# A change to a kernel

A Trainium2 kernel in Tile. Each change is traced through the code before it is run; then its result is given, and at the end why.

## The inputs

From the reference program:

~~~python
kernel_name = 'mk_conv_preact_d2_conv_nhwc192_392c75'
~~~

The reference program's inputs, by name, type and shape:

~~~text
x: float32 [8, 64, 64, 192]
L0_conv_in_proj_w: float32 [768, 192]
L0_conv_conv_w: float32 [384, 1, 3, 3]
L0_conv_conv_b: float32 [384]
L0_conv_x_proj_weight: float32 [2, 44, 384]
L0_conv_dt_projs_weight: float32 [2, 384, 12]
L0_conv_dt_projs_bias: float32 [2, 384]
L0_conv_A_logs: float32 [768, 16]
L0_conv_Ds: float32 [768]
L0_conv_ln_w: float32 [384]
L0_conv_ln_b: float32 [384]
L0_conv_out_proj_w: float32 [192, 384]
L1_conv_in_proj_w: float32 [768, 192]
L1_conv_conv_w: float32 [384, 1, 3, 3]
L1_conv_conv_b: float32 [384]
L1_conv_x_proj_weight: float32 [4, 128, 384]
L1_conv_dt_projs_weight: float32 [4, 384, 96]
L1_conv_dt_projs_bias: float32 [4, 384]
L1_conv_A_logs: float32 [1536, 16]
L1_conv_Ds: float32 [1536]
L1_conv_ln_gamma: float32 [384]
L1_conv_ln_beta: float32 [384]
L1_conv_out_proj_w: float32 [192, 384]
~~~

## The kernel

This version passes the check below.

~~~python
from contextlib import ExitStack
import concourse.bass as bass
import concourse.tile as tile
from concourse import mybir
from concourse.bass import ds
from concourse.masks import make_identity
from concourse._compat import with_exitstack
F32 = mybir.dt.float32
AF = mybir.ActivationFunctionType
ALU = mybir.AluOpType
PSUM = bass.MemoryType.PSUM
DRAM = bass.MemoryType.DRAM
P = 128
B = 8
H = 64
W = 64
L = H * W
C = 192
CP = 96
CT = 2
D = 384
DT = 3
NS = 16
T = 512
NCH = L // T
RB = T // W
GN_EPS = 1e-5
LN_EPS = 1e-5
L0_DIRS = [(False, False), (False, True)]
L1_DIRS = [(False, False), (True, False), (False, True), (True, True)]
def vss_layer(tc, name, x_src, x_dst, w, dirs, rank, gate, consts):
    nc = tc.nc
    ident, grp, mean_w, eps_gn, eps_ln = consts
    K = len(dirs)
    R = rank + 2 * NS
    with ExitStack() as ctx:
        wp = ctx.enter_context(tc.tile_pool(name=f"{name}_w", bufs=1))
        w_in = wp.tile([CP, CT, 2 * D], F32, name="w_in")
        nc.sync.dma_start(out=w_in, in_=w["in_proj"].rearrange("(t p) e -> p t e", p=CP))
        w_x = wp.tile([P, DT, K, R], F32, name="w_x")
        for k in range(K):
            nc.scalar.dma_start(
                out=w_x[:, :, k, :], in_=w["x_proj"][k].rearrange("(t p) r -> p t r", p=P)
            )
        w_dt = wp.tile([rank, K, D], F32, name="w_dt")
        nc.sync.dma_start(out=w_dt, in_=w["dt_w"].rearrange("k r d -> r k d"))
        w_out = wp.tile([P, DT, C], F32, name="w_out")
        nc.scalar.dma_start(out=w_out, in_=w["out_proj"].rearrange("(t p) c -> p t c", p=P))
        cw = wp.tile([P, DT, 9], F32, name="cw")
        nc.sync.dma_start(out=cw, in_=w["conv_w"])
        cb = wp.tile([P, DT], F32, name="cb")
        nc.sync.dma_start(out=cb, in_=w["conv_b"])
        dtb = wp.tile([P, K, DT], F32, name="dtb")
        nc.sync.dma_start(out=dtb, in_=w["dt_b"])
        lnw = wp.tile([P, DT], F32, name="lnw")
        nc.sync.dma_start(out=lnw, in_=w["ln_w"])
        lnb = wp.tile([P, DT], F32, name="lnb")
        nc.sync.dma_start(out=lnb, in_=w["ln_b"])
        dsk = wp.tile([P, K, DT], F32, name="dsk")
        nc.sync.dma_start(out=dsk, in_=w["Ds"])
        a_neg = wp.tile([P, K, DT, NS], F32, name="a_neg")
        nc.sync.dma_start(out=a_neg, in_=w["A_logs"])
        a_flat = a_neg.rearrange("p k t n -> p (k t n)")
        nc.scalar.activation(a_flat, a_flat, AF.Exp)
        nc.vector.tensor_scalar_mul(a_flat, a_flat, -1.0)
        dsum = wp.tile([P, DT], F32, name="dsum")
        nc.vector.tensor_add(dsum, dsk[:, 0, :], dsk[:, 1, :])
        for k in range(2, K):
            nc.vector.tensor_add(dsum, dsum, dsk[:, k, :])
        big = ctx.enter_context(tc.tile_pool(name=f"{name}_big", bufs=1))
        with tc.For_i(0, B, 1) as b:
            xb = x_src[ds(b, 1)].rearrange("o (t p) l -> p (o t) l", p=CP)
            ob = x_dst[ds(b, 1)].rearrange("o (t p) l -> p (o t) l", p=CP)
            xc = big.tile([P, DT, L], F32, name="xc")
            yacc = big.tile([P, DT, L], F32, name="yacc")
            gm = big.tile([CP, CT], F32, name="gm")
            grs = big.tile([CP, CT], F32, name="grs")
            st = big.tile([P, NS, DT], F32, name="st")
            with tc.tile_pool(name=f"{name}_a1", bufs=1) as a1, tc.tile_pool(
                name=f"{name}_a2", bufs=2
            ) as a2, tc.tile_pool(name=f"{name}_psa", bufs=3, space=PSUM) as psa, tc.tile_pool(
                name=f"{name}_psg", bufs=1, space=PSUM
            ) as psg:
                xt = a1.tile([CP, CT, L], F32, name="xt")
                for q in range(4):
                    eng = nc.sync if q % 2 == 0 else nc.scalar
                    eng.dma_start(
                        out=xt[:, :, q * (L // 4) : (q + 1) * (L // 4)],
                        in_=xb[:, :, q * (L // 4) : (q + 1) * (L // 4)],
                    )
                bst = a1.tile([CP, CT, NCH, 6], F32, name="bst")
                mv = a1.tile([CP, CT, 2], F32, name="mv")
                for c in range(NCH):
                    for t in range(CT):
                        nc.vector.bn_stats(bst[:, t, c, :], xt[:, t, c * T : (c + 1) * T])
                for t in range(CT):
                    nc.vector.bn_aggr(mv[:, t, :], bst[:, t, :, :].rearrange("p c s -> p (c s)"))
                pg = psg.tile([CP, CT], F32, name="pg")
                nc.tensor.matmul(pg, grp, mv[:, :, 0], start=True, stop=True)
                nc.vector.tensor_copy(gm, pg)
                dv = a1.tile([CP, CT], F32, name="dv")
                nc.vector.tensor_sub(dv, mv[:, :, 0], gm)
                nc.vector.tensor_mul(dv, dv, dv)
                nc.vector.tensor_add(dv, dv, mv[:, :, 1])
                pg2 = psg.tile([CP, CT], F32, name="pg2")
                nc.tensor.matmul(pg2, grp, dv, start=True, stop=True)
                gsd = a1.tile([CP, CT], F32, name="gsd")
                nc.scalar.activation(gsd, pg2, AF.Sqrt, bias=eps_gn[:CP])
                nc.vector.reciprocal(grs, gsd)
                for c in range(NCH):
                    for t in range(CT):
                        nc.vector.tensor_scalar(
                            xt[:, t, c * T : (c + 1) * T],
                            xt[:, t, c * T : (c + 1) * T],
                            gm[:, t : t + 1],
                            grs[:, t : t + 1],
                            ALU.subtract,
                            ALU.mult,
                        )
                for dt in range(DT):
                    pad = a2.tile([P, H + 2, W + 2], F32, name="pad")
                    nc.gpsimd.memset(pad[:, 0, :], 0.0)
                    nc.gpsimd.memset(pad[:, H + 1, :], 0.0)
                    nc.gpsimd.memset(pad[:, 1 : H + 1, 0:1], 0.0)
                    nc.gpsimd.memset(pad[:, 1 : H + 1, W + 1 : W + 2], 0.0)
                    diag = a2.tile([P, 9, P], F32, name="diag")
                    for s in range(9):
                        nc.gpsimd.tensor_scalar_mul(diag[:, s, :], ident, cw[:, dt, s : s + 1])
                    for c in range(NCH):
                        pi = psa.tile([P, T], F32, name="pi")
                        for t in range(CT):
                            nc.tensor.matmul(
                                pi,
                                w_in[:, t, dt * P : (dt + 1) * P],
                                xt[:, t, c * T : (c + 1) * T],
                                start=(t == 0),
                                stop=(t == CT - 1),
                            )
                        nc.vector.tensor_copy(
                            pad[:, 1 + c * RB : 1 + (c + 1) * RB, 1 : W + 1],
                            pi.rearrange("p (h w) -> p h w", w=W),
                        )
                    for c in range(NCH):
                        pc = psa.tile([P, T], F32, name="pc")
                        for s in range(9):
                            dy, dx = divmod(s, 3)
                            nc.tensor.matmul(
                                pc,
                                diag[:, s, :],
                                pad[:, c * RB + dy : (c + 1) * RB + dy, dx : dx + W],
                                start=(s == 0),
                                stop=(s == 8),
                            )
                        xcs = xc[:, dt, c * T : (c + 1) * T]
                        nc.scalar.activation(xcs, pc, AF.Silu, bias=cb[:, dt : dt + 1])
                        nc.gpsimd.tensor_scalar_mul(
                            yacc[:, dt, c * T : (c + 1) * T], xcs, dsum[:, dt : dt + 1]
                        )
            def part(tl, c, cols):
                if cols:
                    return tl.rearrange("p t (h w) -> p t w h", w=W)[:, :, c * RB : (c + 1) * RB, :]
                return tl.rearrange("p t (h w) -> p t h w", w=W)[:, :, c * RB : (c + 1) * RB, :]
            def split(tl):
                return tl.rearrange("p t (a b) -> p t a b", a=RB)
            with tc.tile_pool(name=f"{name}_b2", bufs=2) as b2, tc.tile_pool(
                name=f"{name}_b3", bufs=3
            ) as b3, tc.tile_pool(name=f"{name}_ps2", bufs=2, space=PSUM) as ps2, tc.tile_pool(
                name=f"{name}_ps1", bufs=1, space=PSUM
            ) as ps1:
                for k, (cols, rev) in enumerate(dirs):
                    order = range(NCH - 1, -1, -1) if rev else range(NCH)
                    last = 0 if rev else T - 1
                    for ci, c in enumerate(order):
                        xck = part(xc, c, cols)
                        pd = ps2.tile([P, T], F32, name="pd", tag="proj", bufs=1)
                        for dt in range(DT):
                            nc.tensor.matmul(
                                pd[:R],
                                w_x[:, dt, k, :],
                                xck[:, dt],
                                start=(dt == 0),
                                stop=(dt == DT - 1),
                            )
                        xdbl = b2.tile([R, T], F32, name="xdbl")
                        nc.scalar.copy(xdbl, pd[:R])
                        pos = b2.tile([P, DT, T], F32, name="pos", bufs=1)
                        ex = b2.tile([P, DT, T], F32, name="ex", tag="hc")
                        for dt in range(DT):
                            pt = ps2.tile([P, T], F32, name="pt", tag="proj", bufs=1)
                            nc.tensor.matmul(
                                pt,
                                w_dt[:, k, dt * P : (dt + 1) * P],
                                xdbl[:rank],
                                start=True,
                                stop=True,
                            )
                            bias = dtb[:, k, dt : dt + 1]
                            nc.scalar.activation(ex[:, dt], pt, AF.Abs, bias=bias)
                            nc.vector.tensor_scalar(pos[:, dt], pt, bias, 0.0, ALU.add, ALU.max)
                        nc.scalar.activation(ex, ex, AF.Exp, scale=-1.0)
                        delta = b2.tile([P, DT, T], F32, name="delta")
                        du = b2.tile([P, DT, T], F32, name="du")
                        nc.gpsimd.tensor_scalar_add(du, ex, 1.0)
                        nc.scalar.activation(delta, du, AF.Ln)
                        nc.vector.scalar_tensor_tensor(
                            du, du, 1.0, ex, ALU.subtract, ALU.subtract
                        )
                        nc.vector.tensor_sub(delta, delta, du)
                        nc.gpsimd.tensor_add(delta, delta, pos)
                        nc.gpsimd.tensor_mul(split(du), split(delta), xck)
                        py = ps1.tile([P, DT, T], F32, name="py")
                        for n in range(NS):
                            pb = ps2.tile([P, T], F32, name="pb", bufs=1)
                            rb = rank + n
                            nc.tensor.matmul(
                                pb,
                                ident[:R, rb : rb + 1].to_broadcast([R, P]),
                                xdbl,
                                start=True,
                                stop=True,
                            )
                            pcb = ps2.tile([P, T], F32, name="pcb", tag="proj", bufs=1)
                            rc = rank + NS + n
                            nc.tensor.matmul(
                                pcb,
                                ident[:R, rc : rc + 1].to_broadcast([R, P]),
                                xdbl,
                                start=True,
                                stop=True,
                            )
                            cs = b2.tile([P, T], F32, name="cs")
                            nc.scalar.copy(cs, pcb)
                            da = b2.tile([P, DT, T], F32, name="da")
                            for dt in range(DT):
                                nc.scalar.activation(
                                    da[:, dt],
                                    delta[:, dt],
                                    AF.Exp,
                                    scale=a_neg[:, k, dt, n : n + 1],
                                )
                            hb = b3.tile([P, DT, T], F32, name="hb")
                            xb_ = ps1.tile([P, DT, T], F32, name="xb_")
                            nc.vector.tensor_mul(
                                xb_, du, pb.unsqueeze(1).to_broadcast([P, DT, T])
                            )
                            for dt in range(DT):
                                h, a, v = hb[:, dt], da[:, dt], xb_[:, dt]
                                if rev:
                                    h, a, v = h[:, ::-1], a[:, ::-1], v[:, ::-1]
                                init = 0.0 if ci == 0 else st[:, n, dt : dt + 1]
                                nc.vector.tensor_tensor_scan(h, a, v, init, ALU.mult, ALU.add)
                            if ci < NCH - 1:
                                nc.gpsimd.tensor_copy(st[:, n, :], hb[:, :, last])
                            hc = b2.tile([P, DT, T], F32, name="hc", tag="hc")
                            nc.gpsimd.tensor_mul(hc, hb, cs.unsqueeze(1).to_broadcast([P, DT, T]))
                            for dt in range(DT):
                                nc.tensor.matmul(
                                    py[:, dt],
                                    ident,
                                    hc[:, dt],
                                    start=(n == 0),
                                    stop=(n == NS - 1),
                                )
                        yk = part(yacc, c, cols)
                        nc.vector.tensor_add(yk, yk, split(py))
            with tc.tile_pool(name=f"{name}_c2", bufs=2) as c2, tc.tile_pool(
                name=f"{name}_psz", bufs=2, space=PSUM
            ) as psz, tc.tile_pool(name=f"{name}_pso", bufs=1, space=PSUM) as pso:
                for c in range(NCH):
                    sl = slice(c * T, (c + 1) * T)
                    xr = c2.tile([CP, CT, T], F32, name="xr")
                    nc.sync.dma_start(out=xr, in_=xb[:, :, sl])
                    xn = c2.tile([CP, CT, T], F32, name="xn")
                    for t in range(CT):
                        nc.vector.tensor_scalar(
                            xn[:, t],
                            xr[:, t],
                            gm[:, t : t + 1],
                            grs[:, t : t + 1],
                            ALU.subtract,
                            ALU.mult,
                        )
                    g = c2.tile([P, DT, T], F32, name="g")
                    for dt in range(DT):
                        pz = psz.tile([P, T], F32, name="pz")
                        for t in range(CT):
                            nc.tensor.matmul(
                                pz,
                                w_in[:, t, D + dt * P : D + (dt + 1) * P],
                                xn[:, t],
                                start=(t == 0),
                                stop=(t == CT - 1),
                            )
                        nc.scalar.activation(g[:, dt], pz, gate)
                    pm = psz.tile([P, T], F32, name="pm")
                    for dt in range(DT):
                        nc.tensor.matmul(
                            pm, mean_w, yacc[:, dt, sl], start=(dt == 0), stop=(dt == DT - 1)
                        )
                    yn = c2.tile([P, DT, T], F32, name="yn")
                    nc.vector.tensor_sub(
                        yn, yacc[:, :, sl], pm.unsqueeze(1).to_broadcast([P, DT, T])
                    )
                    sq = c2.tile([P, DT, T], F32, name="sq")
                    nc.gpsimd.tensor_mul(sq, yn, yn)
                    pv = pso.tile([P, T], F32, name="pv")
                    for dt in range(DT):
                        nc.tensor.matmul(
                            pv, mean_w, sq[:, dt], start=(dt == 0), stop=(dt == DT - 1)
                        )
                    rs = c2.tile([P, T], F32, name="rs")
                    nc.scalar.activation(rs, pv, AF.Sqrt, bias=eps_ln)
                    nc.vector.reciprocal(rs, rs)
                    nc.vector.tensor_mul(yn, yn, rs.unsqueeze(1).to_broadcast([P, DT, T]))
                    for dt in range(DT):
                        nc.vector.tensor_scalar(
                            yn[:, dt],
                            yn[:, dt],
                            lnw[:, dt : dt + 1],
                            lnb[:, dt : dt + 1],
                            ALU.mult,
                            ALU.add,
                        )
                    nc.gpsimd.tensor_mul(yn, yn, g)
                    po = pso.tile([CP, CT, T], F32, name="po")
                    for t in range(CT):
                        for dt in range(DT):
                            nc.tensor.matmul(
                                po[:, t],
                                w_out[:, dt, t * CP : (t + 1) * CP],
                                yn[:, dt],
                                start=(dt == 0),
                                stop=(dt == DT - 1),
                            )
                    ot = c2.tile([CP, CT, T], F32, name="ot")
                    nc.vector.tensor_add(ot, xr, po)
                    nc.sync.dma_start(out=ob[:, :, sl], in_=ot)
@with_exitstack
def two_vss_layers(ctx, tc, x, grp_d, w0, w1, out):
    nc = tc.nc
    cp = ctx.enter_context(tc.tile_pool(name="const", bufs=1))
    ident = cp.tile([P, P], F32, name="ident")
    make_identity(nc, ident)
    mean_w = cp.tile([P, P], F32, name="mean_w")
    nc.vector.memset(mean_w, 1.0 / D)
    eps_gn = cp.tile([P, 1], F32, name="eps_gn")
    nc.vector.memset(eps_gn, GN_EPS)
    eps_ln = cp.tile([P, 1], F32, name="eps_ln")
    nc.vector.memset(eps_ln, LN_EPS)
    grp = cp.tile([CP, CP], F32, name="grp")
    nc.sync.dma_start(out=grp, in_=grp_d)
    consts = (ident, grp, mean_w, eps_gn, eps_ln)
    dp = ctx.enter_context(tc.tile_pool(name="dram", bufs=1, space=DRAM))
    mid = dp.tile([B, C, L], F32, name="mid")
    vss_layer(tc, "l0", x, mid, w0, L0_DIRS, 12, AF.Gelu, consts)
    vss_layer(tc, "l1", mid, out, w1, L1_DIRS, 96, AF.Silu, consts)
def kernel(**inputs):
    import numpy as np
    import concourse.bacc as bacc
    from concourse.bass_utils import run_bass_kernel_spmd
    def by_part(a, lead):
        a = a.reshape(a.shape[:lead] + (DT, P) + a.shape[lead + 1 :])
        return np.moveaxis(a, lead + 1, 0)
    arrays = {}
    arrays["x"] = np.asarray(inputs["x"]).reshape(B, L, C).transpose(0, 2, 1)
    group = C // 32
    arrays["grp"] = np.kron(np.eye(CP // group), np.full((group, group), 1.0 / group)).astype(np.float32)
    layers = (("L0_conv_", 2, "ln_w", "ln_b"), ("L1_conv_", 4, "ln_gamma", "ln_beta"))
    for i, (pre, K, lw, lb) in enumerate(layers):
        g = lambda n: np.asarray(inputs[pre + n])
        laid = {
            "in_proj": g("in_proj_w").T,
            "x_proj": g("x_proj_weight").transpose(0, 2, 1),
            "dt_w": g("dt_projs_weight").transpose(0, 2, 1),
            "out_proj": g("out_proj_w").T,
            "conv_w": by_part(g("conv_w").reshape(D, 9), 0),
            "conv_b": by_part(g("conv_b"), 0),
            "dt_b": by_part(g("dt_projs_bias"), 1),
            "ln_w": by_part(g(lw), 0),
            "ln_b": by_part(g(lb), 0),
            "Ds": by_part(g("Ds").reshape(K, D), 1),
            "A_logs": by_part(g("A_logs").reshape(K, D, NS), 1),
        }
        arrays.update({f"l{i}_{n}": a for n, a in laid.items()})
    arrays = {n: np.ascontiguousarray(a) for n, a in arrays.items()}
    nc = bacc.Bacc("TRN2", target_bir_lowering=False, num_devices=1)
    aps = {
        n: nc.dram_tensor(n, a.shape, mybir.dt.from_np(a.dtype), kind="ExternalInput").ap()
        for n, a in arrays.items()
    }
    out = nc.dram_tensor("out", (B, C, L), F32, kind="ExternalOutput").ap()
    w0, w1 = ({n[3:]: a for n, a in aps.items() if n.startswith(p)} for p in ("l0_", "l1_"))
    with tile.TileContext(nc) as tc:
        two_vss_layers(tc, aps["x"], aps["grp"], w0, w1, out)
    r = run_bass_kernel_spmd(nc, [arrays], core_ids=[0])
    return r.results[0]["out"].transpose(0, 2, 1).reshape(B, H, W, C)
~~~

## The check

Each version is built for the chip and then run in the instruction-level simulator with its race detector on. The run must end, and the outputs must be finite and agree with the reference within bounds. A version can fail by a data race, a semaphore race, a deadlock, NaN or inf, wrong values, a read of memory that it has not written, or a refusal by the build. The simulator fills memory that was never written with NaN and refuses most reads of bytes that still belong to an earlier tile. Tile gives a tile its slot at its first write; tiles of one tag take their slots in the order in which the code first writes them, while other ready work may be reordered; a deadlock over slots is found when the kernel is built. The race detector takes semaphore waits and drains, with what follows from them, as order. Queue order serves between TensorE's matmuls and transposes, except in the row-tile case below; on another engine it does not order a compute instruction's write after an earlier compute instruction's read, whatever the distance. It also counts as data races, when nothing orders them, two engines on one PSUM bank and 32-partition quadrant, reads included; two matmuls from different row tiles of one tiling mode into one bank and quadrant; and two Pool instructions in which different Q7 cores both read or both write the same 16 partitions, the cores being counted from each operand's start partition. A wait on an engine's compute instruction covers its earlier compute instructions. Most reads of SBUF or PSUM bytes last written under another tensor's name are refused, padding included.

## Change 1, to the kernel above

~~~diff
--- before.py
+++ after.py
@@ -24,15 +24,36 @@
 T = 512
 NCH = L // T
 RB = T // W
+Q = 32
+NQ = P // Q
+G = 64
+GC = T // (2 * G)
+S = 2 * G + 2
+NP = NS // 2
 GN_EPS = 1e-5
 LN_EPS = 1e-5
 L0_DIRS = [(False, False), (False, True)]
-L1_DIRS = [(False, False), (True, False), (False, True), (True, True)]
-def vss_layer(tc, name, x_src, x_dst, w, dirs, rank, gate, consts):
+L1_DIRS = [(True, False), (True, True), (False, True), (False, False)]
+L1_ORDER = [1, 3, 2, 0]
+def softplus(nc, out, in_, bias):
+    nc.scalar.activation(out, in_, AF.Softplus, bias=bias)
+def block_diag(nc, out, w, x, dt, first, last):
+    for i in range(NQ):
+        j = (i + dt) % NQ
+        nc.tensor.matmul(
+            out[j * Q : (j + 1) * Q, dt],
+            w[i * Q : (i + 1) * Q],
+            x[i * Q : (i + 1) * Q],
+            start=first,
+            stop=last,
+            tile_position=(i * Q, j * Q),
+        )
+def vss_layer(tc, name, x_src, x_dst, w, dirs, rank, row_b, gate, consts, dram):
     nc = tc.nc
-    ident, grp, mean_w, eps_gn, eps_ln = consts
+    ident, mask, grp, mean_w, eps_gn, eps_ln = consts
+    xcd, yrow, ycol, cscr, dgd = dram
     K = len(dirs)
-    R = rank + 2 * NS
+    R = row_b + 2 * NS
     with ExitStack() as ctx:
         wp = ctx.enter_context(tc.tile_pool(name=f"{name}_w", bufs=1))
         w_in = wp.tile([CP, CT, 2 * D], F32, name="w_in")
@@ -67,18 +88,25 @@
         nc.vector.tensor_add(dsum, dsk[:, 0, :], dsk[:, 1, :])
         for k in range(2, K):
             nc.vector.tensor_add(dsum, dsum, dsk[:, k, :])
-        big = ctx.enter_context(tc.tile_pool(name=f"{name}_big", bufs=1))
-        with tc.For_i(0, B, 1) as b:
-            xb = x_src[ds(b, 1)].rearrange("o (t p) l -> p (o t) l", p=CP)
-            ob = x_dst[ds(b, 1)].rearrange("o (t p) l -> p (o t) l", p=CP)
-            xc = big.tile([P, DT, L], F32, name="xc")
-            yacc = big.tile([P, DT, L], F32, name="yacc")
-            gm = big.tile([CP, CT], F32, name="gm")
-            grs = big.tile([CP, CT], F32, name="grs")
-            st = big.tile([P, NS, DT], F32, name="st")
+        skip = wp.tile([P, DT, Q], F32, name="skip")
+        taps = wp.tile([P, DT, 9, Q], F32, name="taps")
+        for dt in range(DT):
+            nc.vector.tensor_scalar_mul(skip[:, dt, :], mask, dsum[:, dt : dt + 1])
+            for s in range(9):
+                nc.vector.tensor_scalar_mul(taps[:, dt, s, :], mask, cw[:, dt, s : s + 1])
+        gp = ctx.enter_context(tc.tile_pool(name=f"{name}_g", bufs=1))
+        for b in range(B):
+            xb = x_src[b : b + 1].rearrange("o (t p) l -> p (o t) l", p=CP)
+            ob = x_dst[b : b + 1].rearrange("o (t p) l -> p (o t) l", p=CP)
+            xcv = xcd.rearrange("(t p) l -> p t l", p=P)
+            yrv = yrow.rearrange("(t p) l -> p t l", p=P)
+            ycv = ycol.rearrange("(t p) l -> p t l", p=P)
+            gm = gp.tile([CP, CT], F32, name="gm")
+            grs = gp.tile([CP, CT], F32, name="grs")
+            st = gp.tile([P, DT, 2, NP], F32, name="st")
             with tc.tile_pool(name=f"{name}_a1", bufs=1) as a1, tc.tile_pool(
                 name=f"{name}_a2", bufs=2
-            ) as a2, tc.tile_pool(name=f"{name}_psa", bufs=3, space=PSUM) as psa, tc.tile_pool(
+            ) as a2, tc.tile_pool(name=f"{name}_psa", bufs=2, space=PSUM) as psa, tc.tile_pool(
                 name=f"{name}_psg", bufs=1, space=PSUM
             ) as psg:
                 xt = a1.tile([CP, CT, L], F32, name="xt")
@@ -95,17 +123,16 @@
                         nc.vector.bn_stats(bst[:, t, c, :], xt[:, t, c * T : (c + 1) * T])
                 for t in range(CT):
                     nc.vector.bn_aggr(mv[:, t, :], bst[:, t, :, :].rearrange("p c s -> p (c s)"))
-                pg = psg.tile([CP, CT], F32, name="pg")
-                nc.tensor.matmul(pg, grp, mv[:, :, 0], start=True, stop=True)
-                nc.vector.tensor_copy(gm, pg)
+                pg = psg.tile([CP, 2, CT], F32, name="pg")
+                nc.tensor.matmul(pg[:, 0], grp, mv[:, :, 0], start=True, stop=True)
+                nc.vector.tensor_copy(gm, pg[:, 0])
                 dv = a1.tile([CP, CT], F32, name="dv")
                 nc.vector.tensor_sub(dv, mv[:, :, 0], gm)
                 nc.vector.tensor_mul(dv, dv, dv)
                 nc.vector.tensor_add(dv, dv, mv[:, :, 1])
-                pg2 = psg.tile([CP, CT], F32, name="pg2")
-                nc.tensor.matmul(pg2, grp, dv, start=True, stop=True)
+                nc.tensor.matmul(pg[:, 1], grp, dv, start=True, stop=True)
                 gsd = a1.tile([CP, CT], F32, name="gsd")
-                nc.scalar.activation(gsd, pg2, AF.Sqrt, bias=eps_gn[:CP])
+                nc.scalar.activation(gsd, pg[:, 1], AF.Sqrt, bias=eps_gn[:CP])
                 nc.vector.reciprocal(grs, gsd)
                 for c in range(NCH):
                     for t in range(CT):
@@ -117,17 +144,14 @@
                             ALU.subtract,
                             ALU.mult,
                         )
-                for dt in range(DT):
-                    pad = a2.tile([P, H + 2, W + 2], F32, name="pad")
-                    nc.gpsimd.memset(pad[:, 0, :], 0.0)
-                    nc.gpsimd.memset(pad[:, H + 1, :], 0.0)
-                    nc.gpsimd.memset(pad[:, 1 : H + 1, 0:1], 0.0)
-                    nc.gpsimd.memset(pad[:, 1 : H + 1, W + 1 : W + 2], 0.0)
-                    diag = a2.tile([P, 9, P], F32, name="diag")
-                    for s in range(9):
-                        nc.gpsimd.tensor_scalar_mul(diag[:, s, :], ident, cw[:, dt, s : s + 1])
-                    for c in range(NCH):
-                        pi = psa.tile([P, T], F32, name="pi")
+                pad = a1.tile([P, DT, H + 2, W + 2], F32, name="pad")
+                nc.gpsimd.memset(pad[:, :, 0, :], 0.0)
+                nc.gpsimd.memset(pad[:, :, H + 1, :], 0.0)
+                nc.gpsimd.memset(pad[:, :, 1 : H + 1, 0:1], 0.0)
+                nc.gpsimd.memset(pad[:, :, 1 : H + 1, W + 1 : W + 2], 0.0)
+                def project(c):
+                    for dt in range(DT):
+                        pi = psg.tile([P, T], F32, name="pi")
                         for t in range(CT):
                             nc.tensor.matmul(
                                 pi,
@@ -137,132 +161,182 @@
                                 stop=(t == CT - 1),
                             )
                         nc.vector.tensor_copy(
-                            pad[:, 1 + c * RB : 1 + (c + 1) * RB, 1 : W + 1],
+                            pad[:, dt, 1 + c * RB : 1 + (c + 1) * RB, 1 : W + 1],
                             pi.rearrange("p (h w) -> p h w", w=W),
                         )
-                    for c in range(NCH):
-                        pc = psa.tile([P, T], F32, name="pc")
-                        for s in range(9):
-                            dy, dx = divmod(s, 3)
-                            nc.tensor.matmul(
+                project(0)
+                for c in range(NCH):
+                    if c + 1 < NCH:
+                        project(c + 1)
+                    pc = psa.tile([P, DT, T], F32, name="pc")
+                    for s in range(9):
+                        dy, dx = divmod(s, 3)
+                        for dt in range(DT):
+                            block_diag(
+                                nc,
                                 pc,
-                                diag[:, s, :],
-                                pad[:, c * RB + dy : (c + 1) * RB + dy, dx : dx + W],
-                                start=(s == 0),
-                                stop=(s == 8),
-                            )
-                        xcs = xc[:, dt, c * T : (c + 1) * T]
-                        nc.scalar.activation(xcs, pc, AF.Silu, bias=cb[:, dt : dt + 1])
-                        nc.gpsimd.tensor_scalar_mul(
-                            yacc[:, dt, c * T : (c + 1) * T], xcs, dsum[:, dt : dt + 1]
-                        )
-            def part(tl, c, cols):
-                if cols:
-                    return tl.rearrange("p t (h w) -> p t w h", w=W)[:, :, c * RB : (c + 1) * RB, :]
-                return tl.rearrange("p t (h w) -> p t h w", w=W)[:, :, c * RB : (c + 1) * RB, :]
-            def split(tl):
-                return tl.rearrange("p t (a b) -> p t a b", a=RB)
-            with tc.tile_pool(name=f"{name}_b2", bufs=2) as b2, tc.tile_pool(
-                name=f"{name}_b3", bufs=3
-            ) as b3, tc.tile_pool(name=f"{name}_ps2", bufs=2, space=PSUM) as ps2, tc.tile_pool(
-                name=f"{name}_ps1", bufs=1, space=PSUM
-            ) as ps1:
+                                taps[:, dt, s, :],
+                                pad[:, dt, c * RB + dy : (c + 1) * RB + dy, dx : dx + W],
+                                dt,
+                                s == 0,
+                                s == 8,
+                            )
+                    xo = a2.tile([P, DT, T], F32, name="xo")
+                    for dt in range(DT):
+                        nc.scalar.activation(xo[:, dt], pc[:, dt], AF.Silu, bias=cb[:, dt : dt + 1])
+                    nc.sync.dma_start(out=xcv[:, :, c * T : (c + 1) * T], in_=xo)
+            with tc.tile_pool(name=f"{name}_s2", bufs=2) as s2, tc.tile_pool(
+                name=f"{name}_psy", bufs=1, space=PSUM
+            ) as psy, tc.tile_pool(name=f"{name}_psh", bufs=2, space=PSUM) as psh:
+                def view(tl, cols):
+                    if cols:
+                        return tl.rearrange("p t (h w) -> p t w h", w=RB)
+                    return tl.rearrange("p t (h w) -> p t h w", w=W)
+                def load(tl, src, c, across):
+                    if across:
+                        for dt in range(DT):
+                            nc.sync.dma_start(
+                                out=tl[:, dt].rearrange("p (a b) -> p a b", b=RB),
+                                in_=src[:, dt].rearrange("p (a b) -> p a b", b=W)[
+                                    :, :, c * RB : (c + 1) * RB
+                                ],
+                            )
+                    else:
+                        nc.sync.dma_start(out=tl, in_=src[:, :, c * T : (c + 1) * T])
+                steps = []
                 for k, (cols, rev) in enumerate(dirs):
                     order = range(NCH - 1, -1, -1) if rev else range(NCH)
+                    for ci, c in enumerate(order):
+                        steps.append((k, cols, rev, ci, c))
+                def prologue(i):
+                    k, cols, rev, ci, c = steps[i]
+                    slot = i % 2
+                    x_k = s2.tile([P, DT, T], F32, name="x_k")
+                    load(x_k, xcv, c, cols)
+                    xv = view(x_k, cols)
+                    pd = psy.tile([P, T], F32, name="pd", tag="m")
+                    for dt in range(DT):
+                        nc.tensor.matmul(
+                            pd[:R], w_x[:, dt, k, :], xv[:, dt], start=(dt == 0), stop=(dt == DT - 1)
+                        )
+                    xdbl = s2.tile([R, T], F32, name="xdbl", bufs=1)
+                    nc.scalar.copy(xdbl, pd[:R])
+                    for n in range(2):
+                        nc.sync.dma_start(
+                            out=bass.AP(
+                                dgd[slot].tensor,
+                                dgd[slot].offset + n,
+                                [[T * S, NP], [S, T]],
+                            ),
+                            in_=xdbl[row_b + n * NP : row_b + (n + 1) * NP],
+                        )
+                    nc.sync.dma_start(out=cscr[slot], in_=xdbl[row_b + NS : row_b + 2 * NS, :])
+                    delta = s2.tile([P, DT, T], F32, name="delta")
+                    for dt in range(DT):
+                        pt = psy.tile([P, T], F32, name="pt", tag="m")
+                        nc.tensor.matmul(
+                            pt, w_dt[:, k, dt * P : (dt + 1) * P], xdbl[:rank], start=True, stop=True
+                        )
+                        softplus(nc, delta[:, dt], pt, dtb[:, k, dt : dt + 1])
+                    du = s2.tile([P, DT, T], F32, name="du", bufs=1)
+                    dut = s2.tile([P, DT, GC, P], F32, name="dut")
+                    for dt in range(DT):
+                        nc.gpsimd.tensor_mul(
+                            du[:, dt].rearrange("p (g r j) -> p r g j", r=2, j=G),
+                            delta[:, dt].rearrange("p (r g j) -> p r g j", r=2, j=G),
+                            xv[:, dt].rearrange("p (r g) j -> p r g j", r=2),
+                        )
+                        pq = psy.tile([P, GC, P], F32, name="pq", tag="m")
+                        for g in range(GC):
+                            nc.tensor.transpose(pq[:, g], du[:, dt, g * P : (g + 1) * P], ident)
+                        nc.scalar.copy(dut[:, dt], pq)
+                    return slot, xv, delta, dut
+                ready = prologue(0)
+                for i, (k, cols, rev, ci, c) in enumerate(steps):
+                    slot, xv, delta, dut = ready
+                    y_p = None
+                    if k > 0:
+                        across = dirs[k - 1][0] != cols
+                        y_t = s2.tile([P, DT, T], F32, name="y_t", bufs=1)
+                        load(y_t, ycv if dirs[k - 1][0] else yrv, c, across)
+                        y_p = view(y_t, across)
                     last = 0 if rev else T - 1
-                    for ci, c in enumerate(order):
-                        xck = part(xc, c, cols)
-                        pd = ps2.tile([P, T], F32, name="pd", tag="proj", bufs=1)
-                        for dt in range(DT):
-                            nc.tensor.matmul(
-                                pd[:R],
-                                w_x[:, dt, k, :],
-                                xck[:, dt],
-                                start=(dt == 0),
-                                stop=(dt == DT - 1),
-                            )
-                        xdbl = b2.tile([R, T], F32, name="xdbl")
-                        nc.scalar.copy(xdbl, pd[:R])
-                        pos = b2.tile([P, DT, T], F32, name="pos", bufs=1)
-                        ex = b2.tile([P, DT, T], F32, name="ex", tag="hc")
-                        for dt in range(DT):
-                            pt = ps2.tile([P, T], F32, name="pt", tag="proj", bufs=1)
-                            nc.tensor.matmul(
-                                pt,
-                                w_dt[:, k, dt * P : (dt + 1) * P],
-                                xdbl[:rank],
-                                start=True,
-                                stop=True,
-                            )
-                            bias = dtb[:, k, dt : dt + 1]
-                            nc.scalar.activation(ex[:, dt], pt, AF.Abs, bias=bias)
-                            nc.vector.tensor_scalar(pos[:, dt], pt, bias, 0.0, ALU.add, ALU.max)
-                        nc.scalar.activation(ex, ex, AF.Exp, scale=-1.0)
-                        delta = b2.tile([P, DT, T], F32, name="delta")
-                        du = b2.tile([P, DT, T], F32, name="du")
-                        nc.gpsimd.tensor_scalar_add(du, ex, 1.0)
-                        nc.scalar.activation(delta, du, AF.Ln)
-                        nc.vector.scalar_tensor_tensor(
-                            du, du, 1.0, ex, ALU.subtract, ALU.subtract
-                        )
-                        nc.vector.tensor_sub(delta, delta, du)
-                        nc.gpsimd.tensor_add(delta, delta, pos)
-                        nc.gpsimd.tensor_mul(split(du), split(delta), xck)
-                        py = ps1.tile([P, DT, T], F32, name="py")
-                        for n in range(NS):
-                            pb = ps2.tile([P, T], F32, name="pb", bufs=1)
-                            rb = rank + n
-                            nc.tensor.matmul(
-                                pb,
-                                ident[:R, rb : rb + 1].to_broadcast([R, P]),
-                                xdbl,
-                                start=True,
-                                stop=True,
-                            )
-                            pcb = ps2.tile([P, T], F32, name="pcb", tag="proj", bufs=1)
-                            rc = rank + NS + n
-                            nc.tensor.matmul(
-                                pcb,
-                                ident[:R, rc : rc + 1].to_broadcast([R, P]),
-                                xdbl,
-                                start=True,
-                                stop=True,
-                            )
-                            cs = b2.tile([P, T], F32, name="cs")
-                            nc.scalar.copy(cs, pcb)
-                            da = b2.tile([P, DT, T], F32, name="da")
-                            for dt in range(DT):
+                    py = psy.tile([P, DT, T], F32, name="py")
+                    late = []
+                    for m in range(NP):
+                        dg = s2.tile([P, GC, G * 2], F32, name="dg", bufs=4)
+                        for r in range(2):
+                            nc.sync.dma_start(
+                                out=dg[r * G : (r + 1) * G],
+                                in_=dgd[slot][m, r]
+                                .rearrange("(g s) -> g s", g=GC)[:, : G * G * 2]
+                                .rearrange("g (p j) -> p g j", p=G),
+                            )
+                        cr = s2.tile([P, 2, T], F32, name="cr", bufs=3)
+                        nc.sync.dma_start(
+                            out=cr,
+                            in_=cscr[slot].rearrange("(n m) t -> m n t", m=NP)[m : m + 1].to_broadcast([P, 2, T]),
+                        )
+                        h = s2.tile([P, DT, 2, T], F32, name="h")
+                        hc = s2.tile([P, DT, 2, T], F32, name="hc")
+                        for dt in range(DT):
+                            hb = psh.tile([P, 2, T], F32, name="hb")
+                            hv = hb.rearrange("p r (g j) -> p r g j", g=GC)
+                            for g in range(GC):
+                                for r in range(2):
+                                    nc.tensor.matmul(
+                                        hv[:, r, g],
+                                        dut[r * G : (r + 1) * G, dt, g],
+                                        dg[r * G : (r + 1) * G, g],
+                                        start=True,
+                                        stop=True,
+                                        tile_position=(r * G, 0),
+                                    )
+                            da = s2.tile([P, 2, T], F32, name="da", bufs=3)
+                            for n in range(2):
                                 nc.scalar.activation(
-                                    da[:, dt],
+                                    da[:, n],
                                     delta[:, dt],
                                     AF.Exp,
-                                    scale=a_neg[:, k, dt, n : n + 1],
+                                    scale=a_neg[:, k, dt, m + n * NP : m + n * NP + 1],
                                 )
-                            hb = b3.tile([P, DT, T], F32, name="hb")
-                            xb_ = ps1.tile([P, DT, T], F32, name="xb_")
-                            nc.vector.tensor_mul(
-                                xb_, du, pb.unsqueeze(1).to_broadcast([P, DT, T])
-                            )
-                            for dt in range(DT):
-                                h, a, v = hb[:, dt], da[:, dt], xb_[:, dt]
+                            for n in range(2):
+                                o, a = h[:, dt, n], da[:, n]
+                                v = hb.rearrange("p r (j n) -> p n (r j)", n=2)[:, n]
                                 if rev:
-                                    h, a, v = h[:, ::-1], a[:, ::-1], v[:, ::-1]
-                                init = 0.0 if ci == 0 else st[:, n, dt : dt + 1]
-                                nc.vector.tensor_tensor_scan(h, a, v, init, ALU.mult, ALU.add)
-                            if ci < NCH - 1:
-                                nc.gpsimd.tensor_copy(st[:, n, :], hb[:, :, last])
-                            hc = b2.tile([P, DT, T], F32, name="hc", tag="hc")
-                            nc.gpsimd.tensor_mul(hc, hb, cs.unsqueeze(1).to_broadcast([P, DT, T]))
-                            for dt in range(DT):
-                                nc.tensor.matmul(
-                                    py[:, dt],
-                                    ident,
-                                    hc[:, dt],
-                                    start=(n == 0),
-                                    stop=(n == NS - 1),
-                                )
-                        yk = part(yacc, c, cols)
-                        nc.vector.tensor_add(yk, yk, split(py))
+                                    o, a, v = o[:, ::-1], a[:, ::-1], v[:, ::-1]
+                                init = 0.0 if ci == 0 else st[:, dt, n, m : m + 1]
+                                nc.vector.tensor_tensor_scan(o, a, v, init, ALU.mult, ALU.add)
+                            nc.gpsimd.tensor_mul(hc[:, dt], h[:, dt], cr)
+                            if dt == 1:
+                                for f in late:
+                                    f()
+                                late = []
+                        if ci < NCH - 1:
+                            nc.scalar.copy(st[:, :, :, m], h[:, :, :, last])
+                        def reduce(m=m, hc=hc):
+                            for n in range(2):
+                                for dt in range(DT):
+                                    block_diag(nc, py, mask, hc[:, dt, n], dt, m == 0 and n == 0, False)
+                        late.append(reduce)
+                        if m == 1 and i + 1 < len(steps):
+                            ready = prologue(i + 1)
+                    for f in late:
+                        f()
+                    if k == 0:
+                        for dt in range(DT):
+                            block_diag(nc, py, skip[:, dt], xv[:, dt], dt, False, True)
+                    else:
+                        for dt in range(DT):
+                            block_diag(nc, py, mask, y_p[:, dt], dt, False, True)
+                    y_o = s2.tile([P, DT, T], F32, name="y_o", bufs=1)
+                    nc.scalar.copy(y_o, py)
+                    for dt in range(DT):
+                        yd = (ycv if cols else yrv)[:, dt, c * T : (c + 1) * T]
+                        e = dt * Q
+                        nc.sync.dma_start(out=yd[: P - e], in_=y_o[e:, dt])
+                        if e:
+                            nc.sync.dma_start(out=yd[P - e :], in_=y_o[:e, dt])
             with tc.tile_pool(name=f"{name}_c2", bufs=2) as c2, tc.tile_pool(
                 name=f"{name}_psz", bufs=2, space=PSUM
             ) as psz, tc.tile_pool(name=f"{name}_pso", bufs=1, space=PSUM) as pso:
@@ -270,6 +344,8 @@
                     sl = slice(c * T, (c + 1) * T)
                     xr = c2.tile([CP, CT, T], F32, name="xr")
                     nc.sync.dma_start(out=xr, in_=xb[:, :, sl])
+                    yc = c2.tile([P, DT, T], F32, name="yc")
+                    nc.scalar.dma_start(out=yc, in_=yrv[:, :, sl])
                     xn = c2.tile([CP, CT, T], F32, name="xn")
                     for t in range(CT):
                         nc.vector.tensor_scalar(
@@ -294,13 +370,9 @@
                         nc.scalar.activation(g[:, dt], pz, gate)
                     pm = psz.tile([P, T], F32, name="pm")
                     for dt in range(DT):
-                        nc.tensor.matmul(
-                            pm, mean_w, yacc[:, dt, sl], start=(dt == 0), stop=(dt == DT - 1)
-                        )
+                        nc.tensor.matmul(pm, mean_w, yc[:, dt], start=(dt == 0), stop=(dt == DT - 1))
                     yn = c2.tile([P, DT, T], F32, name="yn")
-                    nc.vector.tensor_sub(
-                        yn, yacc[:, :, sl], pm.unsqueeze(1).to_broadcast([P, DT, T])
-                    )
+                    nc.vector.tensor_sub(yn, yc, pm.unsqueeze(1).to_broadcast([P, DT, T]))
                     sq = c2.tile([P, DT, T], F32, name="sq")
                     nc.gpsimd.tensor_mul(sq, yn, yn)
                     pv = pso.tile([P, T], F32, name="pv")
@@ -341,6 +413,10 @@
     cp = ctx.enter_context(tc.tile_pool(name="const", bufs=1))
     ident = cp.tile([P, P], F32, name="ident")
     make_identity(nc, ident)
+    mask = cp.tile([P, Q], F32, name="mask")
+    nc.vector.tensor_add(mask, ident[:, 0:Q], ident[:, Q : 2 * Q])
+    nc.vector.tensor_add(mask, mask, ident[:, 2 * Q : 3 * Q])
+    nc.vector.tensor_add(mask, mask, ident[:, 3 * Q : 4 * Q])
     mean_w = cp.tile([P, P], F32, name="mean_w")
     nc.vector.memset(mean_w, 1.0 / D)
     eps_gn = cp.tile([P, 1], F32, name="eps_gn")
@@ -349,11 +425,23 @@
     nc.vector.memset(eps_ln, LN_EPS)
     grp = cp.tile([CP, CP], F32, name="grp")
     nc.sync.dma_start(out=grp, in_=grp_d)
-    consts = (ident, grp, mean_w, eps_gn, eps_ln)
+    consts = (ident, mask, grp, mean_w, eps_gn, eps_ln)
     dp = ctx.enter_context(tc.tile_pool(name="dram", bufs=1, space=DRAM))
     mid = dp.tile([B, C, L], F32, name="mid")
-    vss_layer(tc, "l0", x, mid, w0, L0_DIRS, 12, AF.Gelu, consts)
-    vss_layer(tc, "l1", mid, out, w1, L1_DIRS, 96, AF.Silu, consts)
+    xcd = dp.tile([D, L], F32, name="xcd")
+    yrow = dp.tile([D, L], F32, name="yrow")
+    ycol = dp.tile([D, L], F32, name="ycol")
+    cscr = [dp.tile([NS, T], F32, name=f"cscr{i}") for i in range(2)]
+    dgd = [dp.tile([NP, 2, T // 2 * S], F32, name=f"dgd{i}") for i in range(2)]
+    with tc.tile_pool(name="zero", bufs=1) as zp:
+        zero = zp.tile([P, T * S // P], F32, name="zero")
+        nc.vector.memset(zero, 0.0)
+        for d in dgd:
+            for n in range(NP):
+                nc.sync.dma_start(out=d[n].rearrange("r (p x) -> (r p) x", p=P // 2), in_=zero)
+    dram = (xcd, yrow, ycol, cscr, dgd)
+    vss_layer(tc, "l0", x, mid, w0, L0_DIRS, 12, 32, AF.Gelu, consts, dram)
+    vss_layer(tc, "l1", mid, out, w1, L1_DIRS, 96, 96, AF.Silu, consts, dram)
 def kernel(**inputs):
     import numpy as np
     import concourse.bacc as bacc
@@ -361,25 +449,34 @@
     def by_part(a, lead):
         a = a.reshape(a.shape[:lead] + (DT, P) + a.shape[lead + 1 :])
         return np.moveaxis(a, lead + 1, 0)
+    rx = np.arange(D).reshape(DT, NQ, Q)
+    rx = np.concatenate([np.roll(rx[dt], dt, axis=0).reshape(-1) for dt in range(DT)])
     arrays = {}
-    arrays["x"] = np.asarray(inputs["x"]).reshape(B, L, C).transpose(0, 2, 1)
+    arrays["x"] = np.asarray(inputs["x"]).reshape(-1, L, C)[:B].transpose(0, 2, 1)
     group = C // 32
     arrays["grp"] = np.kron(np.eye(CP // group), np.full((group, group), 1.0 / group)).astype(np.float32)
-    layers = (("L0_conv_", 2, "ln_w", "ln_b"), ("L1_conv_", 4, "ln_gamma", "ln_beta"))
-    for i, (pre, K, lw, lb) in enumerate(layers):
+    layers = (
+        ("L0_conv_", 2, 12, 32, [0, 1], "ln_w", "ln_b"),
+        ("L1_conv_", 4, 96, 96, L1_ORDER, "ln_gamma", "ln_beta"),
+    )
+    for i, (pre, K, rank, row_b, ko, lw, lb) in enumerate(layers):
         g = lambda n: np.asarray(inputs[pre + n])
+        xp = g("x_proj_weight")[ko][:, :, rx].transpose(0, 2, 1)
+        x_proj = np.zeros((K, D, row_b + 2 * NS), np.float32)
+        x_proj[:, :, :rank] = xp[:, :, :rank]
+        x_proj[:, :, row_b:] = xp[:, :, rank:]
         laid = {
-            "in_proj": g("in_proj_w").T,
-            "x_proj": g("x_proj_weight").transpose(0, 2, 1),
-            "dt_w": g("dt_projs_weight").transpose(0, 2, 1),
-            "out_proj": g("out_proj_w").T,
+            "in_proj": np.concatenate([g("in_proj_w")[:D], g("in_proj_w")[D:][rx]]).T,
+            "x_proj": x_proj,
+            "dt_w": g("dt_projs_weight")[ko][:, rx].transpose(0, 2, 1),
+            "out_proj": g("out_proj_w").T[rx],
             "conv_w": by_part(g("conv_w").reshape(D, 9), 0),
-            "conv_b": by_part(g("conv_b"), 0),
-            "dt_b": by_part(g("dt_projs_bias"), 1),
-            "ln_w": by_part(g(lw), 0),
-            "ln_b": by_part(g(lb), 0),
-            "Ds": by_part(g("Ds").reshape(K, D), 1),
-            "A_logs": by_part(g("A_logs").reshape(K, D, NS), 1),
+            "conv_b": by_part(g("conv_b")[rx], 0),
+            "dt_b": by_part(g("dt_projs_bias")[ko][:, rx], 1),
+            "ln_w": by_part(g(lw)[rx], 0),
+            "ln_b": by_part(g(lb)[rx], 0),
+            "Ds": by_part(g("Ds").reshape(K, D)[ko][:, rx], 1),
+            "A_logs": by_part(g("A_logs").reshape(K, D, NS)[ko][:, rx], 1),
         }
         arrays.update({f"l{i}_{n}": a for n, a in laid.items()})
     arrays = {n: np.ascontiguousarray(a) for n, a in arrays.items()}
~~~

### Trace

1. Hunks in order.
- Constants `Q=32, NQ=4, G=64, GC=4, S=130, NP=8`; `L1_DIRS` reordered; `softplus` by `AF.Softplus`; `block_diag` issues four 32×32-tile matmuls; `R = row_b + 32` (64, 128).
- `skip`, `taps` in `wp`; `For_i` becomes an unrolled loop; `xc`, `yacc` move to DRAM `xcd`, `yrow`, `ycol`; `psa` bufs 2.
- `pg`, `pg2` merge into one tile.
- `pad` holds all three `dt`; `pi` moves to `psg`; `pc` is `[P, DT, T]`; `xo` is stored to `xcd`.
- Scan rewritten: pools `s2`, `psy`, `psh`; `prologue` one step ahead; B scattered into `dgd`, C into `cscr`; `hb` from 64-row tiles; `py` from `block_diag`.
- Phase C loads `yc` from `yrow`.
- `mask`, DRAM tiles, zero fill of `dgd`.
- Host: permutation `rx`, order `ko`, padded `x_proj`.

2. PSUM space. Phase A: `pc` 3 banks × 2 = 6, `pg` 1, `pi` 1, total 8. Phase B: tag `m` 1, `py` 3, `hb` 2 × 2 = 4, total 8. Both fit exactly.

3. SBUF, phase B, KiB per partition: `x_k` 12, `xdbl` 2, `delta` 12, `du` 6, `dut` 12, `y_t` 6, `dg` 8, `cr` 12, `h` 24, `hc` 24, `da` 12, `y_o` 6, total 136. Weights for layer 1 add about 25 (`w_in` 6, `w_x` 6, `w_dt` 6, `w_out` 2.3, `taps` 3.4, small ones). Phase A: `xt` 32, `pad` 51, `xo` 12. All well below 208.

4. Do row tiles collide in `block_diag`? Row tile `i` writes bank `dt`, quadrant `j = (i + dt) % 4`. For fixed `dt` the map is one to one: `dt=1` sends rows 0,1,2,3 to quadrants 1,2,3,0. Each bank and quadrant of `pc` or `py` therefore has a single row tile. The slice `out[j*Q:(j+1)*Q, dt]` starts at the column tile, and `w`, `x` start at `i*Q`. `start=first` clears one bank and quadrant, which holds only that group; the Trainium skill, "PSUM — Partial Sum Buffer", states that groups in different quadrants of a bank are independent.

5. Do the `hb` matmuls collide? `hv[:, r, g]` is bank `r`, columns `g*128..g*128+127`, row tile `r*64`. One row tile per bank, and `r` keeps its bank when the slot is reused. Each is a single `start=True, stop=True` matmul, so clearing bits leaves neighbouring data. The two scan reads with step 2 span both banks on VectorE alone. `pq` takes four fp32 transposes into one bank, each overwriting.

6. Channel permutation. `np.roll(rx[dt], dt, axis=0)` puts channel block `i` at position `(i+dt)%4`, matching the conv output. `taps` and the first half of `in_proj` stay unpermuted, as `pad` is; `cb`, `dtb`, `Ds`, `A_logs`, `x_proj` use `rx`. `py` is shifted once more; the store `yd[:P-e] <- y_o[e:, dt]` with `e = dt*32` and the wrap-around DMA undo it. For `dt=2`: `y_o` partition 64 goes to row 0. `yc` is then in `rx` order like `lnw`, the gate and `w_out`.

7. Diagonal scratch. Write offset: `m*T*S + t*130 + n`, with `T*S = 66560` the size of `dgd[slot][m]`. For `t = r*256 + g*64 + j` this is `r*33280 + g*8320 + j*130 + n`. The read takes the first 8192 of each 8320 as `[p=64, 128]`: `j*130 + n = j*128 + (2j+n)`, so partition `j`, column `2j+n`. Last: `j=63, n=1` gives 8191, inside. All other bytes are the zeros written by DMA into the same tile: 128 × 520 = 66560 per `d[n]`. `du` is laid `(g r j)`, so `dut` partition `r*64+j` of block `g` is the same time. `v` at `(r j)` gives `r*256 + g*64 + j`. State index `m + n*NP` agrees in `xdbl` rows, `a_neg` and `cr`.

8. Is the scatter DMA legal? Its destination `[[T*S, NP], [S, T]]` has a non-contiguous last dim. The Trainium skill, "DMA: Bandwidth & Descriptors", says this lowers to one descriptor per element, with a limit of 65,535 per engine; here 4096 elements over 8 engines is 512 each. The hardware limit is met. Whether the builder accepts it without a flag, the Trainium skill does not say.

9. Is the scatter ordered? It is built by hand from `dgd[slot].tensor`. Prologue `i+1`, issued at `m == 1` of step `i`, writes slot `(i+1)%2`, last read in step `i-1`, and read next in step `i+1`. All are on the sync queue, which does not order these DMAs, so order rests on Tile tracking the tensor named in the access pattern. The access names that tile's own tensor; `cscr`, `xcd`, `yrow`, `ycol` go through ordinary views.

10. `y` traffic. Layer 0: `k=0` writes `yrow`, `k=1` reversed loads chunk 7 just written, adds, rewrites. Layer 1: `k=0,1` use `ycol` with `across` false, viewed `(h w)` flat in column time. `k=2`: `across` true, loads `ycol[w, h in chunk]` as `(a=64, b=8)`, viewed to `[8, 64]` row time. `k=3` ends in `yrow`, which phase C reads. `L1_ORDER = [1,3,2,0]` maps to the old directions (T,F), (T,T), (F,T), (F,F), equal to the new list. `skip` is added once at `k == 0` with `xv` in the same time order. In `du`, `xv[:, dt]` `[8, 64]` splits as `r=2, g=4`.

11. Slot cycles. `hc` bufs 2: `reduce(m)` is issued at `dt == 1` of `m+1`, before `hc` of `m+2` needs that slot; `hb` for `m+2` follows it on TensorE. `x_k`, `delta`, `dut` bufs 2 hold steps `i` and `i+1`; prologue `i+2` comes after step `i` ends. `y_t` bufs 1 is loaded at the start of step `i+1` after its reader in step `i`; that reader needs only work traced earlier. `py` is first written at `m=1`, after the previous `y_o` copy. `st[..., m]` is written for `ci < 7` and read for `ci > 0`. No cycle appears.

12. `AF.Softplus`. The old code built softplus from Abs, Exp and Ln. The Trainium skill, "ScalarE: Activation LUTs", gives an open-ended function list without it and describes the tables as approximate. Neither its availability nor its accuracy follows from the printed lines. It is a new operand with nothing to confirm it, and the error feeds `exp(delta*A)` across 4096 steps.

13. Weighing. Banks, indices, permutation and slots close on printed lines. No certain fault was found. Open points are refusal of `AF.Softplus` or of the element-wise scatter, then an untracked race on `dgd`. The riskiest access is the scatter, closed in value by `[: G * G * 2]` with stride 130 and in order by `slot = i % 2` with Tile's tracking. The forecast is a pass, with a build refusal the next most likely result.

Verdict before the run: it passes the check (chance of passing: 52 in 100).

### Result

The version passed the check. It also gave the right result on a Trainium2 chip.

## Why change 1 passed

A near version failed with a data race:

~~~text
PsumBankConflict: PSUM bank conflict (core 0): PE WRITE(py_6723) and the earlier PE WRITE(py_6723) both use PSUM bank 2, partitions 0-31, and nothing orders them: the earlier instruction is PE instruction #4645 and engine PE is only synchronized with PE instructions through #4622. PSUM collision: two Tensor Engine matmuls from different row tiles (stationary operands at SBUF partitions 96 and 0, tiling mode 32x32) write the same PSUM bank quadrant (partitions 0-31 and 0-31) without ordering. The PE array runs different row tiles of one tiling mode concurrently; on trn2 this is NRT error 1004 (PSUM_COLLISION) at 4 or more fp32 columns per matmul and silently wrong sums at 1-2 columns.
[cut]
~~~

From that version to this one (the hunks that bear on the fault; 3 others are left out):

~~~diff
--- before.py
+++ after.py
@@ -329,17 +329,13 @@
                     else:
                         for dt in range(DT):
-                            for j in range(NQ):
-                                jj = slice(j * Q, (j + 1) * Q)
-                                nc.tensor.matmul(
-                                    py[jj, dt],
-                                    mask[jj],
-                                    y_p[jj, dt],
-                                    start=False,
-                                    stop=True,
-                                    tile_position=(j * Q, j * Q),
-                                )
+                            block_diag(nc, py, mask, y_p[:, dt], dt, False, True)
                     y_o = s2.tile([P, DT, T], F32, name="y_o", bufs=1)
                     nc.scalar.copy(y_o, py)
-                    nc.sync.dma_start(out=(ycv if cols else yrv)[:, :, c * T : (c + 1) * T], in_=y_o)
+                    for dt in range(DT):
+                        yd = (ycv if cols else yrv)[:, dt, c * T : (c + 1) * T]
+                        e = dt * Q
+                        nc.sync.dma_start(out=yd[: P - e], in_=y_o[e:, dt])
+                        if e:
+                            nc.sync.dma_start(out=yd[P - e :], in_=y_o[:e, dt])
             with tc.tile_pool(name=f"{name}_c2", bufs=2) as c2, tc.tile_pool(
                 name=f"{name}_psz", bufs=2, space=PSUM
~~~

The weakest place is `py`, which has three kinds of 32×32-tile writers: `reduce`, the `skip` term and the carried `y_p`. The deciding rule is given by the message and by the Trainium skill, "PSUM — Partial Sum Buffer", which agree: two unordered matmuls from different row tiles of one tiling mode may not write one bank and quadrant. At 4 or more fp32 columns this is error 1004, and these matmuls write 512.

All three writers here go through `block_diag`, where `j = (i + dt) % NQ` gives each quadrant of `py[:, dt]` one fixed row tile. The line that keeps this true is `block_diag(nc, py, mask, y_p[:, dt], dt, False, True)`.

The near version added `y_p` with `tile_position=(j * Q, j * Q)`. For `dt = 0` the two maps coincide. For `dt = 1`, `reduce` writes partitions 0-31 from `i = 3`, operand partition 96, while the `y_p` matmul writes them from partition 0. That matches "partitions 96 and 0"; `dt = 2` would give 64. The pair is likely those two matmuls, with bank 2 likely `py[:, 1]`.

Since `y_p` is now rotated with the rest, the stores `yd[: P - e]` from `y_o[e:, dt]` and `yd[P - e :]` from `y_o[:e, dt]` undo the rotation after every step. The chip run gave the right result.

The trace in hindsight. Step 4 decided it: one row tile per bank and quadrant under `j = (i + dt) % NQ`, with step 6 showing that the store undoes the shift. Step 4 did not list the three writers of `py`, and step 13 ranked the `dgd` scatter riskiest, whereas the near version broke at the `y_p` matmul.

Step 9 rested on a guess that Tile tracks the hand-built `bass.AP`; the race detector reported nothing on `dgd`. Steps 8 and 12 left doubts open: the build accepted the element-wise scatter and `AF.Softplus`, and the chip result shows the accuracy sufficed for these inputs.

To carry over. When matmuls with `tile_position` accumulate into one PSUM tile, list every writer of that tile and check that each bank and quadrant gets the same row tile from all of them. A rotation of quadrants that applies to the carried term too must be undone, here at the store.
